# A change to a kernel

A Trainium2 kernel in raw Bass. Each change is traced through the code before it is run; then its result is given, and at the end why.

## The inputs

The reference program's inputs, by name, type and shape:

~~~text
x: float32 [8, 256, 256]
ctx_1024: float32 [8, 256, 256]
mask_BxSxS2_ik1: int32 [8, 256, 256]
L0_xattn_Wq: float32 [256, 256]
L0_xattn_bq: float32 [256]
L0_xattn_Wk: float32 [256, 256]
L0_xattn_bk: float32 [256]
L0_xattn_Wv: float32 [256, 256]
L0_xattn_bv: float32 [256]
L0_xattn_Wo: float32 [256, 256]
L0_xattn_bo: float32 [256]
L0_ffn_router_W: float32 [256, 8]
L0_ffn_router_b: float32 [8]
L0_ffn_W1: float32 [8, 256, 1024]
L0_ffn_b1: float32 [8, 1024]
L0_ffn_W2: float32 [8, 1024, 256]
L0_ffn_b2: float32 [8, 256]
L1_xattn_w_q: float32 [1024, 256]
L1_xattn_w_k: float32 [1024, 256]
L1_xattn_w_v: float32 [1024, 256]
L1_xattn_w_o: float32 [256, 1024]
L1_ffn_gate_w: float32 [8, 256]
L1_ffn_w1: float32 [8, 1024, 256]
L1_ffn_w2: float32 [8, 256, 1024]
L1_ffn_w3: float32 [8, 1024, 256]
L2_ffn_CB: float32 [256, 256]
L2_ffn_SCB: float32 [256]
L2_ffn_bias: float32 [256]
L3_xattn_Wq: float32 [256, 256]
L3_xattn_bq: float32 [256]
L3_xattn_Wk: float32 [256, 256]
L3_xattn_bk: float32 [256]
L3_xattn_Wv: float32 [256, 256]
L3_xattn_bv: float32 [256]
L3_ffn_w1: float32 [1024, 256]
L3_ffn_conv_w: float32 [1024, 1, 3]
L3_ffn_conv_b: float32 [1024]
L3_ffn_w2: float32 [256, 1024]
~~~

## The kernel

This version passes the check below. Parts that the changes do not touch are left out, as marked.

~~~python
from contextlib import ExitStack, contextmanager
import concourse.bass as bass
from concourse import mybir
F32 = mybir.dt.float32
F32R = mybir.dt.float32r
BF16 = mybir.dt.bfloat16
I32 = mybir.dt.int32
U32 = mybir.dt.uint32
ALU = mybir.AluOpType
ACT = mybir.ActivationFunctionType
AX = mybir.AxisListType
P = 128
B, S, D = 8, 256, 256
DK = D // P
TT = B * S // P
TB = S // P
H = 16
D0, D1 = D // H, 64
# ... lines 19 to 21 left out
NEG = -float(2 ** 100)
# ... lines 23 to 40 left out
def attention0(nc, top, x, xt, io, consts, router, load_consts, make_consts):
    G, NG, W = 4, H // 4, 32
    U = H // 2
    HB = P // D0
    HALF, ROWS = P // 2, 3 * D0
    AHEAD = U + 1
    PARTS = ((0, 0, 1), (0, 1, 0))
    LAND = 16 * len(PARTS[0]) * DK
    ST, SC, OB, MB = 0, 2, 4, 6
    with top.stage() as ctx:
# ... lines 51 to 53 left out
        wo = sb("wo", [P, NG, D])
# ... lines 55 to 58 left out
        neg, negT = sb("neg", [P, 3, TB, S], BF16), sb("negT", [P, 3, TB, S], BF16)
        part = sb("part", [P, 2, 2, DK, S], F32R)
        qs, ks = sb("qs", [P, 3, U, S], F32R), sb("ks", [P, 3, U, S], F32R)
# ... lines 62 to 66 left out
        recip, wide = sb("recip", [P, NG * TB * G]), sb("wide", [P, NG * TB * G, W])
        oraw, onorm = sb("oraw", [P, NG, S]), sb("onorm", [P, NG, S])
        rw, logits, xs = router
        xn0, xn1 = sb("xn0", [P, TB, D]), sb("xn1", [P, TB, D])
        st0, st1 = sb("st0", [P, TB, 6]), sb("st1", [P, TB, 6])
        mv0, mv1 = sb("mv0", [P, TB, 2]), sb("mv1", [P, TB, 2])
        half, ve, guess, square, rstd0, rstd1 = (sb(n, [P, TB]) for n in ("half", "ve", "guess", "square", "rstd0", "rstd1"))
        ps = ctx.enter_context(nc.psum_tensor("a0_ps", [P, 8, 512], F32))
        O = ps[:, OB:OB + 2, :].rearrange("p a (c n) -> p (a c) n", c=2)
        (q_in, k_in, v_in, out_in, ctx_in0, ctx_in1, mask_in, set_done, ones_set, q_proj, k_proj, v_proj, q_high, k_high, q_low, k_low,
         q_stacked, v_out, neg_ready, s_ready, max_done, mt_ready, mhi_done, mlo_done, mrow_landed, st_ready,
         exp_done, pv_done, o_out, sums_ready, l_ready, recip_done, wide_done, norm_done, wo_ready, resid_done,
         x_in0, x_in1, half_set, parts_done, stats0, stats1, root_chain, root0, root1, norm0, norm1, turned0, turned1,
         out0, out1, routed, logits_out, stored, ident_in, consts_in, consts_made) = (
             top.semaphore("a0_" + n) for n in (
                 "q_in", "k_in", "v_in", "out_in", "ctx_in0", "ctx_in1", "mask_in", "set_done", "ones_set", "q_proj", "k_proj", "v_proj",
                 "q_high", "k_high", "q_low", "k_low", "q_stacked", "v_out", "neg_ready", "s_ready", "max_done",
                 "mt_ready", "mhi_done", "mlo_done", "mrow_landed", "st_ready", "exp_done", "pv_done", "o_out",
                 "sums_ready", "l_ready", "recip_done", "wide_done", "norm_done", "wo_ready", "resid_done",
                 "x_in0", "x_in1", "half_set", "parts_done", "stats0", "stats1", "root_chain", "root0", "root1", "norm0", "norm1",
                 "turned0", "turned1", "out0", "out1", "routed", "logits_out", "stored", "ident_in", "consts_in", "consts_made"))
        k_stacked = top.for_indirect("a0_k_stacked")
        ctx_in, x_in = (ctx_in0, ctx_in1), (x_in0, x_in1)
        block = ctx.enter_context(nc.Block())
        def is_batch(b):
            return 0 <= b < B
        def is_unit(m):
# ... lines 94 to 99 stand in the diff
                    for j in range(DK):
                        engine.dma_start((qs, ks)[w][j * HALF + t * D0:j * HALF + (t + 1) * D0, b % 3, :, :].bitcast(F32),
                                         part[:, n, w, j, :].bitcast(F32)).then_inc((q_stacked, k_stacked)[w], 16)
        steps = range(-3 * U, B * U + U + 5)
        @block.sync
        def _(sp):
            def load_ctx(b):
                sp.wait_ge(v_proj, b - 1)
                sp.dma_start(ctxT[:, b % 2, :, :], io["ctxT"][b].rearrange("(k p) s -> p k s", p=P)
                             ).then_inc(ctx_in[b % 2], 16)
            def load_mask(b):
                if b >= 1:
                    sp.wait_ge(neg_ready, b)
                sp.dma_start(mask[:, :, :], io["mask"][b].rearrange("(t p) s -> p t s", p=P)).then_inc(mask_in, 16)
                sp.dma_start(maskT[:, :, :], io["maskT"][b].rearrange("(t p) s -> p t s", p=P)).then_inc(mask_in, 16)
            def stack(b):
                if b >= 3:
                    sp.wait_ge(st_ready, (b - 2) * U)
                sp.wait_ge(q_high, b + 1)
                to_stack(sp, 0, 0, b)
                sp.wait_ge(q_low, b + 1)
                to_stack(sp, 0, 1, b)
                if b >= 1:
                    sp.wait_ge(k_high, b + 1)
                    to_stack(sp, 1, 0, b)
                    sp.wait_ge(k_low, b + 1)
                    to_stack(sp, 1, 1, b)
            def shift_rows(b):
                sp.wait_ge(mlo_done, b + 1)
                for n in range(2):
                    for j in range(2):
                        row = j * HALF + ROWS + n
                        sp.dma_start(qs[row:row + 1, b % 3, :, :].bitcast(F32), mpart[j * U:(j + 1) * U, n, :].bitcast(F32)
# ... lines 133 to 147 left out
            sp.dma_start(wo[:, :, :], io["a0_wo"].rearrange("k p n -> p k n")).then_inc(out_in, 16)
# ... lines 149 to 167 left out
        def _(pe):
            def project(w, which, src, done):
                for c in range(DK):
                    for k in range(DK):
                        mm = pe.matmul(ps[:, MB + which, c * S:(c + 1) * S], w[:, k, c * P:(c + 1) * P], src[k],
                                       start=(k == 0), stop=(k == DK - 1))
                mm.then_inc(done, 1)
            def queries(b):
# ... lines 176 to 178 left out
                if b >= 4:
                    pe.wait_ge(resid_done, b - 3)
# ... lines 181 to 188 left out
            def values(b):
                pe.wait_ge(k_low, b + 1)
                if b == 0:
                    pe.wait_ge(v_in, 16 * 2)
                if b >= 3:
                    pe.wait_ge(norm_done, 2 * (b - 2))
                for t in range(TB):
                    for k in range(DK):
                        mm = pe.matmul(ps[:, MB + 1, t * S:(t + 1) * S], ctxT[:, b % 2, k, t * P:(t + 1) * P], wv[:, k, :],
                                       start=(k == 0), stop=(k == DK - 1))
                mm.then_inc(v_proj, 1)
            def shut(first, which, b):
                for j in range(2):
                    for t in range(TB):
                        pe.matmul(ps[:, first + j, t * S:(t + 1) * S], consts["identb"][:, :], which[:, b % 3, t, :],
                                  start=(t == 0), stop=False, skip_group_check=True)
            def pairs(first, left, right, rows, b, u, opens):
                for t in range(TB):
                    for j in range(2):
                        r = slice(j * HALF, j * HALF + rows)
                        mm = pe.matmul(ps[:, first + j, t * S:(t + 1) * S], left[r, b % 3, u, t * P:(t + 1) * P],
                                       right[r, b % 3, u, :], start=opens and t == 0, stop=True, skip_group_check=True)
                return mm
            def scores(k):
                m = k + AHEAD
                if k == 0:
                    pe.wait_ge(max_done, AHEAD)
# ... lines 216 to 226 stand in the diff
                    elif m >= 2:
                        pe.wait_ge(max_done, m - 1)
                    if m % U == 0:
                        pe.wait_ge(q_stacked, (m // U + 1) * LAND)
                        pe.wait_ge(k_stacked, (m // U + 1) * LAND)
                    pairs(bank(m), qs, ks, ROWS, m // U, m % U, True).then_inc(s_ready, 1)
# ... lines 233 to 239 stand in the diff
                    pe.wait_ge(o_out, 2 * (b - 1) + 1)
                for t in range(TB):
                    mm = pe.transpose(ps[0:H, OB, t * P:(t + 1) * P], top_s[:, t, :, :].rearrange("p j u -> p (j u)"),
                                      consts["ident"][:, :])
                mm.then_inc(mt_ready, 1)
            def weigh(b, n):
                pe.wait_ge(exp_done, b * U + (2 * n + 2))
                if n == 0:
                    pe.wait_ge(v_out, b + 1)
                    pe.wait_ge(mlo_done, b + 1)
                    if b == 0:
                        pe.wait_ge(ones_set, 2)
                    else:
                        pe.wait_ge(recip_done, b)
                if n == NG // 2 and b >= 1:
                    pe.wait_ge(o_out, 2 * b)
                if n == NG // 2:
                    pe.wait_ge(out0, min(b + 4, B))
                    if b >= 2:
                        pe.wait_ge(logits_out, b - 1)
                for t in range(TB):
                    for g in range(G):
                        mm = pe.matmul(O[W * g:W * (g + 1), n, :], V[:, b % 3, t, G * n + g, :],
                                       pT[:, n % 2, g, t, :], start=(t == 0), stop=(t == TB - 1))
                mm.then_inc(pv_done, 1)
            def turn_sums(b):
                if b + 1 < B:
                    pe.wait_ge(mlo_done, b + 2)
                pe.wait_ge(o_out, b * 2 + 2)
                for n in range(NG):
                    for t in range(TB):
                        c = (n % 2 * TB + t) * P
                        mm = pe.transpose(ps[:, OB + n // 2, c:c + P], oraw[:, n, t * P:(t + 1) * P],
                                          consts["ident"][:, :])
                mm.then_inc(sums_ready, 1)
            def spread_sums(b):
                made = min(b + 4, B)
                pe.wait_ge(wide_done, b + 1)
                pe.wait_ge(q_low, made)
                pe.wait_ge(k_low, made)
                if b + 3 >= B:
                    pe.wait_ge(v_out, B)
                for c in range(2):
                    for n in range(2):
                        for t in range(TB):
                            g0 = ((2 * c + n) * TB + t) * G
                            mm = pe.transpose(ps[:, MB + c, (n * TB + t) * P:(n * TB + t + 1) * P],
                                              wide[:, g0:g0 + G, :].rearrange("p g w -> p (g w)"),
                                              consts["ident"][:, :])
                    mm.then_inc(l_ready, 1)
            def output(b, t):
                if b == 0 and t == 0:
                    pe.wait_ge(out_in, 16)
# ... lines 293 to 302 stand in the diff
                    for n in range(DK):
                        mm = pe.transpose(ps[:, OB + 1, n * S + t * P:n * S + (t + 1) * P], xn[:, t, n * P:(n + 1) * P],
                                          consts["ident"][:, :])
                mm.then_inc(done, 1)
            def route(b):
                pe.wait_ge(out1, b + 1)
                for t in range(TB):
                    for n in range(DK):
                        row = b * S + t * P
                        mm = pe.matmul(ps[:, OB + 1, t * E:(t + 1) * E], xt[:, n, row:row + P], rw[:, n, :],
                                       start=(n == 0), stop=(n == DK - 1))
                mm.then_inc(routed, 1)
            def rows_behind(i):
                pe.wait_ge(out0, min(i + 4, B))
                pe.wait_ge(recip_done, min(i, B))
                if i >= 3:
                    pe.wait_ge(logits_out, i - 2)
                turn_rows(i - 2, xn1, norm1, turned1)
            for k in steps:
                i, u = k // U, k % U
                scores(k)
                if u == 0 and is_batch(i + 2):
                    queries(i + 2)
                if u == 0 and is_batch(i - 1):
# ... lines 327 to 333 stand in the diff
                        pe.wait_ge(recip_done, i)
                    if i >= 3:
                        pe.wait_ge(logits_out, i - 2)
                    turn_rows(i + 3, xn0, norm0, turned0)
                if u == 3 and is_batch(i - 1):
                    spread_sums(i - 1)
                if i >= B and u == 3 and is_batch(i - 2):
                    rows_behind(i)
                if i >= B and u == (6 if i == B else 4) and is_batch(i - 2):
                    route(i - 2)
                if u in (2, 4, 6) and is_batch(i):
                    weigh(i, u // 2 - 1)
                if u in (4, 5) and is_batch(i - 1):
                    output(i - 1, u - 4)
                if i < B and u == 4 and is_batch(i - 2):
                    rows_behind(i)
                if i < B and u == 5 and is_batch(i - 2):
                    if i == 2:
                        pe.wait_ge(consts_in, consts["loads"])
# ... lines 353 to 359 stand in the diff
        @block.gpsimd
        def _(pool):
            pool.memset(half[:, :], -0.5).then_inc(half_set, 1)
            pool.memset(ks[:, :, :, :].bitcast(F32), 1.0).then_inc(set_done, 1)
            pool.wait_ge(half_set, 1)
            def widen(b):
                pool.wait_ge(recip_done, b + 1)
                if b >= 1:
                    pool.wait_ge(l_ready, b * 2)
                pool.tensor_copy(wide[:, :, :], recip[:, :].unsqueeze(2).to_broadcast([P, NG * TB * G, W])
                                 ).then_inc(wide_done, 1)
            step = chained(pool, root_chain)
            def root(b, mv, stats_done, rstd, normed, done):
                pool.wait_ge(stats_done, b + 1)
                if b >= 1:
                    pool.wait_ge(normed, TB * b)
                step(pool.tensor_scalar(ve[:, :], mv[:, :, 1], 1.0, EPS, ALU.mult, ALU.add))
                step(pool.tensor_tensor(guess[:, :], ve[:, :], half[:, :], ALU.pow))
                step(pool.tensor_tensor(square[:, :], guess[:, :], guess[:, :], ALU.mult))
                step(pool.tensor_tensor(ve[:, :], square[:, :], ve[:, :], ALU.mult))
                step(pool.tensor_scalar(ve[:, :], ve[:, :], -0.5, 1.5, ALU.mult, ALU.add))
                pool.tensor_tensor(rstd[:, :], guess[:, :], ve[:, :], ALU.mult).then_inc(done, 1)
                pool.wait_ge(done, b + 1)
            for i in range(-3, B + 2):
                if is_batch(i + 3):
                    root(i + 3, mv0, stats0, rstd0, norm0, root0)
                if is_batch(i - 1):
                    widen(i - 1)
                if is_batch(i - 1):
                    root(i - 1, mv1, stats1, rstd1, norm1, root1)
        @block.scalar
        def _(act):
# ... lines 392 to 394 left out
            act.dma_start(wq[:, :, :], io["a0_wq"].rearrange("k p n -> p k n")).then_inc(q_in, 16)
            act.dma_start(ctxT[:, 1, :, :], io["ctxT"][1].rearrange("(k p) s -> p k s", p=P)).then_inc(ctx_in[1], 16)
            def first_keys():
                act.wait_ge(set_done, 1)
                act.wait_ge(k_high, 1)
                to_stack(act, 1, 0, 0)
                act.wait_ge(k_low, 1)
                to_stack(act, 1, 1, 0)
            def rows_turned(b, ready, done):
                act.wait_ge(ready, b + 1)
                act.activation(xt[:, :, b * S:(b + 1) * S], ps[:, OB + 1, :].rearrange("p (k s) -> p k s", k=DK), ACT.Copy
                               ).then_inc(done, 1)
            def keep_logits(b):
                act.wait_ge(routed, b + 1)
                act.activation(logits[:, b * TB:(b + 1) * TB, :],
                               ps[:, OB + 1, 0:TB * E].rearrange("p (t e) -> p t e", t=TB), ACT.Copy).then_inc(logits_out, 1)
            def high(b, n, proj, done):
                act.wait_ge(proj, b + 1)
                if b >= 1:
                    act.wait_ge((q_stacked, k_stacked)[n], b * LAND)
                for c in range(DK):
                    a = act.activation(part[:, 0, n, c, :], ps[:, MB + n, c * S:(c + 1) * S], ACT.Identity,
                                       bias=bqk[:, n, c:c + 1])
                a.then_inc(done, 1)
            def exps(k):
                b, u = k // U, k % U
                act.wait_ge(st_ready, k + 1)
# ... lines 422 to 428 stand in the diff
                    act.wait_ge(mrow_landed, b * 64)
                act.mul(mpart[:, 0, :], ps[0:H, OB, 0:S], -1.0).then_inc(mhi_done, 1)
            for k in steps:
                i, u = k // U, k % U
                if is_unit(k):
                    exps(k)
                if u == 0 and is_batch(i + 2):
                    high(i + 2, 0, q_proj, q_high)
                if u == 1 and (i == -3 or i >= -1 and is_batch(i + 2)):
# ... lines 438 to 444 stand in the diff
                if u == (4 if i < B else 3) and is_batch(i - 2):
                    rows_turned(i - 2, turned1, out1)
                if u == (5 if i < B else 6 if i == B else 4) and is_batch(i - 2):
                    keep_logits(i - 2)
                if u == 6 and is_batch(i + 1):
                    split_maxima(i + 1)
        @block.vector
        def _(dve):
            count = [0]
            def statistics(b, st, mv, root_done, done):
                for t in range(TB):
                    dve.bn_stats(st[:, t, :], x[:, b * TB + t, :]).then_inc(parts_done, 1)
                count[0] += TB
                dve.wait_ge(parts_done, count[0])
                if b >= 1:
                    dve.wait_ge(root_done, b)
                for t in range(TB):
                    ins = dve.bn_aggr(mv[:, t, :], st[:, t, :])
                ins.then_inc(done, 1)
            def normalise_rows(b, mv, rstd, root_done, turned, xn, done):
                dve.wait_ge(root_done, b + 1)
                if b >= 1:
                    dve.wait_ge(turned, b)
                for t in range(TB):
                    dve.tensor_scalar(xn[:, t, :], x[:, b * TB + t, :], mv[:, t, 0:1], rstd[:, t:t + 1],
                                      ALU.subtract, ALU.mult).then_inc(done, 1)
            def prepare(b):
                dve.wait_ge(mask_in, b * 32 + 32)
                if b >= 3:
                    dve.wait_ge(st_ready, (b - 2) * U)
                dve.tensor_scalar(neg[:, b % 3, :, :], mask[:, :, :], 0.0, NEG, ALU.is_equal, ALU.mult)
                dve.tensor_scalar(negT[:, b % 3, :, :], maskT[:, :, :], 0.0, NEG, ALU.is_equal, ALU.mult
                                  ).then_inc(neg_ready, 1)
            def low(b, n, ready, done):
                dve.wait_ge(ready, b + 1)
                for c in range(DK):
                    a = dve.scalar_tensor_tensor(out=part[:, 1, n, c, :], in0=ps[:, MB + n, c * S:(c + 1) * S],
# ... lines 482 to 484 left out
            def add_bias(b):
# ... lines 486 to 490 left out
                dve.tensor_tensor(V[:, b % 3, :, :, 0:D0], ps[:, MB + 1, :].rearrange("p (t h w) -> p t h w", t=TB, h=H),
                                  bv[:, :].rearrange("p (h w) -> p h w", h=H).unsqueeze(1).to_broadcast([P, TB, H, D0]),
                                  ALU.add).then_inc(v_out, 1)
            def maximum(m):
# ... lines 495 to 497 left out
                if m:
                    dve.wait_ge(max_done, m)
                for j in range(2):
                    for t in range(TB):
                        a = dve.tensor_tensor_reduce(out=shut_s[:, j, t, :], in0=ps[:, bank(m) + j, t * S:(t + 1) * S],
                                                     in1=neg[:, m // U % 3, t, :], scale=1.0, scalar=2 * NEG,
                                                     op0=ALU.add, op1=ALU.max,
                                                     accum_out=top_s[:, t, j, m % U:m % U + 1])
                a.then_inc(max_done, 1)
            def split_maxima(b):
                dve.wait_ge(mhi_done, b + 1)
                dve.scalar_tensor_tensor(out=mpart[:, 1, :], in0=ps[0:H, OB, 0:S], scalar=-1.0, in1=mpart[:, 0, :],
                                         op0=ALU.mult, op1=ALU.subtract).then_inc(mlo_done, 1)
            def take_out(b, c):
                dve.wait_ge(pv_done, b * NG + 2 * c + 2)
                if b >= 1:
                    dve.wait_ge(norm_done, b * 2)
                    dve.wait_ge(sums_ready, b)
                dve.tensor_copy(oraw[:, 2 * c:2 * c + 2, :].rearrange("p a n -> p (a n)"), ps[:, OB + c, :]
                                ).then_inc(o_out, 1)
            def reciprocals(b):
                dve.wait_ge(sums_ready, b + 1)
                if b >= 1:
                    dve.wait_ge(wide_done, b)
                sums = ps[:, OB:OB + 2, :].rearrange("p a (n g w) -> p (a n) g w", g=G, w=W)[:, :, :, D0]
                dve.reciprocal(recip[:, :].rearrange("p (a g) -> p a g", g=G), sums).then_inc(recip_done, 1)
            def normalise(b):
# ... lines 525 to 539 stand in the diff
                    if (k + AHEAD) % U == 0:
                        dve.wait_ge(neg_ready, (k + AHEAD) // U + 1)
                    maximum(k + AHEAD)
                if u == 0 and is_batch(i + 2):
                    low(i + 2, 0, q_high, q_low)
                if u == 0 and is_batch(i + 3):
                    dve.wait_ge(x_in[(i + 3) % 2], 16 * ((i + 3) // 2 + 1))
                    statistics(i + 3, st0, mv0, root0, stats0)
                if i == -3 and u == 0:
                    dve.wait_ge(ident_in, 16)
                    make_consts(dve, consts_made, False)
                    dve.wait_ge(consts_made, 2)
                if i == 1 and u == 4:
                    dve.wait_ge(consts_in, consts["loads"])
                    make_consts(dve, consts_made, True)
                if u == 2 and is_batch(i + 3):
                    normalise_rows(i + 3, mv0, rstd0, root0, turned0, xn0, norm0)
                if i == -3 and u == 3:
                    dve.wait_ge(k_in, 16 * 2)
                    low(0, 1, k_high, k_low)
                if i == -2 and u == 1:
                    dve.memset(V[:, :, :, :, :], 0.0).then_inc(ones_set, 1)
                    dve.wait_ge(ones_set, 1)
                    dve.memset(V[:, :, :, :, D0:D0 + 1].rearrange("p s t h w -> p (s t) h w"), 1.0).then_inc(ones_set, 1)
                if u == (4 if i < B else 2) and is_batch(i - 2):
                    if i >= 3:
                        dve.wait_ge(stored, 16 * (i - 2))
                    normalise_rows(i - 2, mv1, rstd1, root1, turned1, xn1, norm1)
                if u == 1 and is_batch(i - 1):
                    reciprocals(i - 1)
                if u == 1 and i >= -1 and is_batch(i + 2):
                    low(i + 2, 1, k_high, k_low)
                if u == (2 if i < 0 else 5) and is_batch(i + 2):
                    prepare(i + 2)
                if u == 3 and is_batch(i - 1):
# ... lines 575 to 583 stand in the diff
                    split_maxima(i + 1)
                if u == 7 and is_batch(i + 2):
                    add_bias(i + 2)
                if u == 7 and is_batch(i):
                    take_out(i, 1)
def split_weights(nc, ctx, io, spare):
    H64 = H * D1
    names = ("wq", "wk", "wv", "wo")
    shapes = ([P, DK, H64], [P, DK, H64], [P, DK, H64], [P, H64 // P, D])
    high = [ctx.enter_context(nc.sbuf_tensor("a1_%s_high" % n, s, F32R)) for n, s in zip(names, shapes)]
    low = [ctx.enter_context(nc.sbuf_tensor("a1_%s_low" % n, s, F32R)) for n, s in zip(names, shapes)]
    raw = [spare[:, n, :] for n in range(2)]
    FIRST = 4
    def beside(pool, i, loaded, made):
        def load(n):
            if n >= 2:
                pool.wait_ge(made, 4 * (n - 1))
            pool.dma_start(raw[n % 2].rearrange("p (a n) -> p a n", a=shapes[n][1]),
                           io["a1_" + names[n]].rearrange("k p n -> p k n")).then_inc(loaded, 16)
        if i in (1, 2):
            load(i - 1)
        if FIRST <= i < FIRST + 16:
            n, step = divmod(i - FIRST, 4)
            cols = slice(step // 2 * H64, (step // 2 + 1) * H64)
            h, l = (t[:, :, :].rearrange("p a n -> p (a n)")[:, cols] for t in (high[n], low[n]))
            if step == 0:
                pool.wait_ge(loaded, 16 * (n + 1))
# ... lines 611 to 646 left out
def attention1(nc, top, x, xt, io, consts, weights, ys, dest, share, router, kept, load_projections):
    U, W = H // 2, D1
    TRI = S + P
    SCORE, SHARE, TURN, VALUE, OUT = 2, 3, 4, 5, 10
    PASSES = ((0, 0), (1, 0), (0, 1))
    QK, OB, SB, TB_ = 0, 1, 2, 6
    AHEAD, BEHIND, ROUTE = U - 3, 2 * U + 7, 3 * U + 3
    rw, logits, xs = router
    with top.stage() as ctx:
# ... lines 656 to 658 left out
        wq, wk, wv, wo = ((h[:, :, :], l[:, :, :]) for h, l in zip(high, low))
# ... lines 660 to 672 left out
        ps = ctx.enter_context(nc.psum_tensor("a1_ps", [P, 8, 512], F32))
        o_ps = ps[:, TB_:TB_ + 2, TRI:TRI + P]
        (ctx_in0, ctx_in1, src_high, src_split, qk_proj, v_proj, qk_high, qk_low,
         v_out, s_ready, max_done, bias_done, exp_done, recip_done, shares_done, t_ready, t_out0, t_out1, pv_done,
         o_high, o_low, wo_ready, resid_done, half_set, added, parts_done, stats2, stats3, root_chain, root2, root3,
         norm2, norm3, turned2, turned3, out2, out3, routed, logits_out, stored, projections_in) = (
             top.semaphore("a1_" + n) for n in (
                 "ctx_in0", "ctx_in1", "src_high", "src_split",
                 "qk_proj", "v_proj", "qk_high", "qk_low", "v_out", "s_ready",
                 "max_done", "bias_done", "exp_done", "recip_done", "shares_done", "t_ready", "t_out0", "t_out1",
                 "pv_done", "o_high", "o_low", "wo_ready", "resid_done", "half_set", "added", "parts_done", "stats2",
# ... lines 684 to 689 left out
        def is_batch(b):
            return 0 <= b < B
# ... lines 692 to 721 left out
        def _(pe):
# ... lines 723 to 742 left out
            def output(m):
                t, c0 = m // 4 % TB, m % 4 * 2
                pe.wait_ge(o_low, upto(m // U * U + c0 + 1))
                if m % U == 0 and m >= U:
                    pe.wait_ge(resid_done, m // U)
                for c in (c0, c0 + 1):
                    mm = three(ps[:, OB, t * S:(t + 1) * S],
                               [[a[:, m // U % 2 * U + c, t * P:(t + 1) * P]] for a in o], [[w[:, c, :]] for w in wo],
                               start=(c == 0), stop=(c == U - 1))
                mm.then_inc(wo_ready, 1)
            def turn(u):
# ... lines 754 to 757 left out
                elif u == 1:
# ... lines 759 to 765 left out
            def scores(u):
                s = u % 2
                if u >= 2:
                    pe.wait_ge(exp_done, upto(u - 2, 4))
# ... lines 770 to 802 left out
            def project_values(u):
                slot, half = u // U % 2, u // 4 % 2
                if u >= 3:
                    pe.wait_ge(exp_done, upto(u - 3, 4))
# ... lines 807 to 811 left out
            def turn_rows(b, n, xn, normed, done):
                for t in range(TB):
                    pe.wait_ge(normed, TB * b + t + 1)
                    if n >= 5 and t == 0:
                        pe.wait_ge(exp_done, upto(min(n - 3, B * U - 2), 4))
# ... lines 817 to 820 left out
            def route(b, n):
                pe.wait_ge(out3, b + 1)
                pe.wait_ge(exp_done, upto(min(n - 3, B * U - 2), 4))
# ... lines 824 to 854 left out
        def _(act):
# ... lines 856 to 878 left out
            def exps(u):
# ... lines 880 to 885 left out
                for i in range(2):
                    for t in range(TB):
                        act.activation(prob[:, s, i, t * P:(P if t == 0 else TRI)],
                                       ps[:, SB + 2 * s + i, t * S:(t * S + P * (t + 1))], ACT.Exp,
                                       bias=bias[:, s, t, i:i + 1], scale=float(D1) ** -0.5,
                                       accum_out=total[:, s, t, i:i + 1]).then_inc(exp_done, 1)
# ... lines 892 to 923 left out
        def _(dve):
            count = [0]
# ... lines 926 to 931 left out
            def statistics(b, st, mv, before, until, root_done, done):
                dve.wait_ge(before, until)
                for t in range(TB):
                    dve.bn_stats(st[:, t, :], x[:, b * TB + t, :]).then_inc(parts_done, 1)
                count[0] += TB
                dve.wait_ge(parts_done, count[0])
                if b >= 1:
                    dve.wait_ge(root_done, b)
                for t in range(TB):
                    ins = dve.bn_aggr(mv[:, t, :], st[:, t, :])
                ins.then_inc(done, 1)
# ... lines 943 to 949 left out
            def out_parts(u):
                s, before = u % (2 * U), u - 2 * U
                dve.wait_ge(pv_done, upto(u))
                if before >= 0:
                    dve.wait_ge(wo_ready, upto(before // U * U + 4 + before % U // 2))
# ... lines 955 to 958 left out
            def residual(u):
                dve.wait_ge(wo_ready, upto(u))
                rows = x[:, u // U * TB:(u // U + 1) * TB, :]
                dve.tensor_tensor(rows, ps[:, OB, :].rearrange("p (t d) -> p t d", t=TB), rows, ALU.add
                                  ).then_inc(resid_done, 1)
# ... lines 964 to 968 left out
            def maxima(u):
                s = u % 2
                dve.wait_ge(s_ready, upto(u))
                if u >= 2:
                    dve.wait_ge(bias_done, upto(u - 2))
                    dve.wait_ge(exp_done, upto(u - 2, 4))
                for t in range(TB):
                    dve.tensor_reduce(top_s[:, s, t, :], ps[:, SB + 2 * s:SB + 2 * s + 2, t * S:t * S + P * (t + 1)], AX.X, ALU.max
                                      ).then_inc(max_done, 1)
                dve.wait_ge(max_done, upto(u, 2))
                dve.tensor_scalar(bias[:, s, :, :], top_s[:, s, :, :], -float(D1) ** -0.5, None, ALU.mult
# ... lines 980 to 986 left out
            def reciprocals(u):
                s = u % 2
                dve.wait_ge(exp_done, upto(u, 4))
# ... lines 990 to 1000 left out
            for n in steps:
# ... lines 1002 to 1021 left out
                if behind(n, 2 * U + 2) is not None:
                    b = behind(n, 2 * U + 2)
                    statistics(b, st3, mv3, resid_done, b + 1, root3, stats3)
# ... lines 1025 to 1081 left out
def chained(engine, sem):
    count = [0]
    def step(ins):
        count[0] += 1
        ins.then_inc(sem, 1)
        engine.wait_ge(sem, count[0])
    return step
def gates0(nc, top, logits, hot, weight, consts):
    with top.stage() as ctx:
# ... lines 1091 to 1102 left out
        def _(act):
            act.wait_ge(shifted, 1)
            act.activation(ex[:, :, :], lb[:, :, :], ACT.Exp).then_inc(exped, 1)
# ... lines 1106 to 1143 left out
def shares1(nc, top, logits, hot1, m1, m2, r1, r2, ctx):
# ... lines 1145 to 1149 left out
    def scalar_work(act):
        act.wait_ge(shifted, 1)
        act.activation(ex1[:, :, :], t1[:, :, :], ACT.Exp).then_inc(exped, 1)
        act.activation(ex2[:, :, :], t2[:, :, :], ACT.Exp).then_inc(exped, 1)
# ... lines 1154 to 1175 left out
def expert_weights(nc, ctx, tag, io, gated):
# ... lines 1177 to 1185 left out
    w["first"] = [nc.alloc_semaphore(name=tag + "first%d" % s) for s in range(2)]
    w["arrivals"] = [16 * (3 if gated else 4), 16 * (3 if gated else 2)]
    def load_first(sp, table, s):
# ... lines 1189 to 1194 left out
        elif s == 0:
# ... lines 1196 to 1200 left out
def dispatch(nc, top, tag, hots, dest, table, NT, order, consts, load_first, xs, weights, kept=None):
    with top.stage() as ctx:
# ... lines 1203 to 1242 left out
        def _(dve):
# ... lines 1244 to 1264 left out
            step(dve.tensor_scalar(base[:, :], base[:, :], float(P), None, ALU.mult))
# ... lines 1266 to 1276 left out
            dve.scalar_tensor_tensor(out=slot[:, :, :], in0=tile[:, :, :], scalar=-float(P), in1=destf[:, :, :],
# ... lines 1278 to 1347 left out
        py = ctx.enter_context(nc.psum_tensor(tag + "py", [P, 2, 512], F32))
# ... lines 1349 to 1527 left out
        py = ctx.enter_context(nc.psum_tensor(tag + "py", [P, 2, 512], F32))
# ... lines 1529 to 1746 left out
def middle(nc, top, x, kept, io, consts, w, ys, dest, weights):
    K = len(weights)
    TURN, AOUT, KV, QP, SC, KP, VP, TP = range(8)
    with top.stage() as ctx:
# ... lines 1751 to 1755 left out
        cbs, scale = sb("cbs", [P, DK, D]), sb("scale", [P, D])
# ... lines 1757 to 1768 left out
        ps = ctx.enter_context(nc.psum_tensor("m_ps", [P, 8, 512], F32))
        gathered = [top.for_indirect("m_gathered%d" % s) for s in range(2)]
        (cx_in0, cx_in1, half_set, scaled, added, parts_done, stats4, stats5, stats6, root_chain,
         root4, root5, root6, norm4, norm5, norm6, turned4, turned5, turned6, out4, out5, out6, kv_ready, kv_out,
         a_ready, resid4, biased, s_ready, resid5, q_ready, q_out, k_ready, k_out, v_ready, v_out, sc_ready, max_done,
         shift_done, exp_done, p_turned, p_out, recip_done, pv_ready, resid6, stats7, asum_done, sum_ready, wchain,
         w1_near, w2_near, w1_done, w2_done) = (top.semaphore("m_" + n) for n in (
             "cx_in0", "cx_in1", "half_set", "scaled", "added", "parts_done", "stats4", "stats5",
             "stats6", "root_chain", "root4", "root5", "root6", "norm4", "norm5", "norm6", "turned4", "turned5",
             "turned6", "out4", "out5", "out6", "kv_ready", "kv_out", "a_ready", "resid4", "biased", "s_ready",
             "resid5", "q_ready", "q_out", "k_ready", "k_out", "v_ready", "v_out", "sc_ready", "max_done",
             "shift_done", "exp_done", "p_turned", "p_out", "recip_done", "pv_ready", "resid6", "stats7", "asum_done",
# ... lines 1781 to 1784 left out
        def is_batch(b):
            return 0 <= b < B
# ... lines 1787 to 1847 left out
        def _(dve):
            count = [0]
# ... lines 1850 to 1859 left out
            def statistics(b, st, mv, before, until, root_done, done):
                dve.wait_ge(before, until)
                for t in range(TB):
                    dve.bn_stats(st[:, t, :], x[:, b * TB + t, :]).then_inc(parts_done, 1)
                count[0] += TB
                dve.wait_ge(parts_done, count[0])
                if b >= 1:
                    dve.wait_ge(root_done, b)
                for t in range(TB):
                    ins = dve.bn_aggr(mv[:, t, :], st[:, t, :])
                ins.then_inc(done, 1)
# ... lines 1871 to 1877 left out
            def maxima(b):
                dve.wait_ge(sc_ready, b + 1)
                dve.tensor_reduce(top_s[:, :], bank(SC), AX.X, ALU.max).then_inc(max_done, 1)
                dve.wait_ge(max_done, b + 1)
                if b >= 1:
                    dve.wait_ge(exp_done, TB * b)
                dve.tensor_scalar(shift[:, :], top_s[:, :], -float(D) ** -0.5, None, ALU.mult).then_inc(shift_done, 1)
# ... lines 1885 to 1891 left out
            def residual6(b):
                dve.wait_ge(exp_done, TB * (b + 1))
# ... lines 1894 to 1902 left out
            def last_statistics(b):
                dve.wait_ge(resid6, TB * (b + 1))
                for t in range(b * TB, (b + 1) * TB):
                    dve.bn_stats(w["stats"][:, t, :], x[:, t, :]).then_inc(stats7, 1)
# ... lines 1907 to 1931 left out
            dve.tensor_scalar(scale[:, :], w["scb"][:, :], 1.0 / 127.0, None, ALU.mult).then_inc(scaled, 1)
            dve.wait_ge(scaled, 1)
            dve.tensor_tensor(cbs[:, :, :], w["cb"][:, :, :], scale[:, :].unsqueeze(1).to_broadcast([P, DK, D]), ALU.mult
# ... lines 1935 to 1966 left out
        def _(pe):
# ... lines 1968 to 2019 left out
            def scores(b):
# ... lines 2021 to 2023 left out
                if b >= 1:
                    pe.wait_ge(exp_done, TB * b)
                for t in range(TB):
                    for k in range(DK):
                        mm = pe.matmul(bank(SC)[:, t, :], qT[:, k, t * P:(t + 1) * P], kT[:, b, k, :],
                                       start=(k == 0), stop=(k == DK - 1))
                mm.then_inc(sc_ready, 1)
            def turn_shares(b):
                pe.wait_ge(exp_done, TB * (b + 1))
# ... lines 2033 to 2093 left out
        def _(act):
# ... lines 2095 to 2097 left out
            def key_values(b):
# ... lines 2099 to 2101 left out
                act.activation(kv[:, b % 3, :, :], bank(KV), ACT.Copy, scale=1.0 / S).then_inc(kv_out, 1)
# ... lines 2103 to 2111 left out
            def exps(b):
# ... lines 2113 to 2116 left out
                for t in range(TB):
                    act.activation(pr[:, t, :], bank(SC)[:, t, :], ACT.Exp, bias=shift[:, t:t + 1],
                                   scale=float(D) ** -0.5, accum_out=l[:, t:t + 1]).then_inc(exp_done, 1)
# ... lines 2120 to 2153 left out
def bit_ffn(nc, top, x, ident, consts, w, out):
    BANKS = 3
    with top.stage() as ctx:
# ... lines 2157 to 2163 left out
        amax, amaxc, rec, qs, qr = (sb(n, [P, TB]) for n in ("amax", "amaxc", "rec", "qs", "qr"))
# ... lines 2165 to 2175 left out
        (pads_set, magic_set, comb, rooted, xn_done, prep, q1_done, q2_done, x_turned, x_high, x_low, h_ready, y0_done, y1_done,
         y2_done, silu_done, s_turned, red_done, s1_done, sq_done, q_turned, sqT_out, o_ready, resid_done, stored) = (
             top.semaphore("f3_" + n) for n in (
                 "pads_set", "magic_set", "comb", "rooted", "xn_done", "prep", "q1_done", "q2_done",
                 "x_turned", "x_high", "x_low", "h_ready", "y0_done", "y1_done", "y2_done", "silu_done", "s_turned",
                 "red_done", "s1_done", "sq_done", "q_turned", "sqT_out", "o_ready", "resid_done", "stored"))
# ... lines 2182 to 2190 left out
        def is_batch(n):
            return 0 <= n < B
# ... lines 2193 to 2195 left out
        def _(sp):
            with sp.Fori(0, B) as b:
                sp.wait_ge(resid_done, 2 * b + 2)
# ... lines 2199 to 2202 left out
        def _(dve):
# ... lines 2204 to 2230 left out
            def token_scale(pair, b, k):
                if k == 0:
                    dve.wait_ge(xn_done, upto(pair, 2 * b + 1, 2))
                    ins = dve.tensor_reduce(amax[:, :], xn[:, :, :], AX.X, ALU.max, apply_absolute_value=True)
                else:
                    dve.wait_ge(prep, upto(pair, 5 * b + k - 1, 5))
                if k == 1:
                    ins = dve.tensor_scalar(amaxc[:, :], amax[:, :], 1e-5, None, ALU.max)
                if k == 2:
                    ins = dve.reciprocal(rec[:, :], amaxc[:, :])
                if k == 3:
                    ins = dve.tensor_scalar(qs[:, :], rec[:, :], 127.0, None, ALU.mult)
                if k == 4:
                    ins = dve.tensor_scalar(qr[:, :], amaxc[:, :], 1.0 / 127.0, None, ALU.mult)
                ins.then_inc(prep, 1)
# ... lines 2246 to 2264 left out
            def tile_scale(pair, b, t, k):
# ... lines 2266 to 2279 left out
                if k == 4:
                    if i >= TB:
                        dve.wait_ge(resid_done, upto(pair, i - TB, TB))
# ... lines 2283 to 2288 left out
            def residual(pair, b, t):
# ... lines 2290 to 2293 left out
                dve.scalar_tensor_tensor(out=xs, in0=po[:, 0:D], scalar=sqr[:, t:t + 1], in1=xs,
                                         op0=ALU.mult, op1=ALU.add).then_inc(resid_done, 1)
# ... lines 2296 to 2316 left out
        def _(act):
# ... lines 2318 to 2320 left out
            def rounded(pair, b):
                for t in range(TB):
# ... lines 2323 to 2325 left out
                    act.activation(q1[:, t, :], xn[:, t, :], ACT.Identity, bias=magic[:, 0:1], scale=qs[:, t:t + 1]
# ... lines 2327 to 2332 left out
            def middle_tap(pair, b, f):
# ... lines 2334 to 2337 left out
                act.activation(y[:, f, :], ph[:, f % BANKS, 1:S + 1], ACT.Identity, bias=cb[:, f:f + 1],
                               scale=cwu[:, f, 1:2]).then_inc(y0_done, 1)
# ... lines 2340 to 2383 left out
        def _(pe):
# ... lines 2385 to 2421 left out
            def product(pair, b, t):
                i = TB * b + t
                pe.wait_ge(sqT_out, upto(pair, i, TB))
                if i >= 1:
                    pe.wait_ge(resid_done, upto(pair, i - 1, TB))
# ... lines 2427 to 2511 left out
def lay_out(i):
# ... lines 2513 to 2517 left out
    def padded(a):
        out = np.zeros(a.shape[:-1] + (H, 32), np.float32)
        out[..., :D0] = a.reshape(a.shape[:-1] + (H, D0))
# ... lines 2521 to 2526 left out
    for n in "qk":
        io["a0_w" + n] = io["a0_w" + n].reshape(D, H // 2, 2, D0).transpose(0, 2, 3, 1).reshape(DK, P, D)
    io["a0_bqk"] = np.stack([f["L0_xattn_b" + n].reshape(H // 2, 2, D0).transpose(2, 0, 1).reshape(P, DK)
                             for n in "qk"], 1)
    io["a0_bv"] = rows(f["L0_xattn_bv"])
    wo = padded(f["L0_xattn_Wo"])
    wo[:, 0, D0] = f["L0_xattn_bo"]
    io["a0_wo"] = t(wo.reshape(D, H * 32)).reshape(H * 32 // P, P, D)
# ... lines 2535 to 2569 left out
~~~

## The check

Each version is built for the chip and then run in the instruction-level simulator with its race detector on. The run must end, and the outputs must be finite and agree with the reference within bounds. A version can fail by a data race, a semaphore race, a deadlock, NaN or inf, wrong values, a read of memory that it has not written, or a refusal by the build. The simulator fills memory that was never written with NaN and refuses most reads of bytes that still belong to an earlier tile.

## Change 1, to the kernel above

~~~diff
--- before.py
+++ after.py
@@ -94,6 +94,10 @@
             return 0 <= m < B * U
         def bank(m):
             return ST if m < AHEAD and m % 2 else SC
+        def turned_bank(k):
+            return SC if k + AHEAD >= B * U and k % 2 else ST
+        def out_bank(b, t):
+            return MB + (t if b == B - 1 else 0)
         def to_stack(engine, w, n, b):
             for t, which in enumerate(PARTS[w]):
                 if which == n:
@@ -216,11 +220,14 @@
                 if is_unit(k):
                     if k % U == 0:
                         pe.wait_ge(neg_ready, k // U + 1)
-                    if k >= 1:
+                    if k + AHEAD >= B * U:
+                        pe.wait_ge(max_done, B * U)
+                        pe.wait_ge(exp_done, k - 1)
+                    elif k >= 1:
                         pe.wait_ge(exp_done, k)
                     if k == 0:
                         pe.wait_ge(consts_made, 2)
-                    shut(ST, negT, k // U)
+                    shut(turned_bank(k), negT, k // U)
                 if is_unit(m):
                     if m >= AHEAD:
                         pe.wait_ge(max_done, m)
@@ -233,7 +240,7 @@
                 if is_unit(k):
                     if k % U == 0:
                         pe.wait_ge(mrow_landed, (k // U + 1) * 64)
-                    pairs(ST, ks, qs, ROWS + 2, k // U, k % U, False).then_inc(st_ready, 1)
+                    pairs(turned_bank(k), ks, qs, ROWS + 2, k // U, k % U, False).then_inc(st_ready, 1)
             def turn_maxima(b):
                 pe.wait_ge(max_done, b * U + U)
                 if b >= 1:
@@ -293,10 +300,9 @@
                 if t == 0:
                     pe.wait_ge(norm_done, b * 2 + 2)
                 for n in range(NG):
-                    mm = pe.matmul(ps[:, MB, t * S:(t + 1) * S], onorm[:, n, t * P:(t + 1) * P], wo[:, n, :],
+                    mm = pe.matmul(ps[:, out_bank(b, t), t * S:(t + 1) * S], onorm[:, n, t * P:(t + 1) * P], wo[:, n, :],
                                    start=(n == 0), stop=(n == NG - 1))
-                if t == TB - 1:
-                    mm.then_inc(wo_ready, 1)
+                mm.then_inc(wo_ready, 1)
             def turn_rows(b, xn, normed, done):
                 for t in range(TB):
                     pe.wait_ge(normed, TB * b + t + 1)
@@ -327,7 +333,7 @@
                     turn_sums(i - 1)
                 if u == 1 and (i == -3 or i >= -1 and is_batch(i + 2)):
                     keys(max(i + 2, 0))
-                if u == (2 if i < 0 else 3) and is_batch(i + 3):
+                if u == (2 if i < -1 else 5 if i < 0 else 3) and is_batch(i + 3):
                     if i == -3:
                         pe.wait_ge(ident_in, 16)
                     if i >= 1:
@@ -353,7 +359,7 @@
                     route(i - 2)
                 if u == 6 and is_batch(i + 1):
                     turn_maxima(i + 1)
-                if u == 7 and is_batch(i + 2):
+                if u == (1 if i == -2 else 7) and is_batch(i + 2):
                     values(i + 2)
                 if u == 7 and is_batch(i):
                     weigh(i, NG - 1)
@@ -422,7 +428,7 @@
                 if k >= 4:
                     act.wait_ge(pv_done, k // 2 - 1)
                 act.activation(pT[:, u // 2 % 2, 2 * (u % 2):2 * (u % 2) + 2, :, :].rearrange("p j t n -> p j (t n)"),
-                               ps[:, ST:ST + 2, :], ACT.Exp, scale=float(D0) ** -0.5).then_inc(exp_done, 1)
+                               ps[:, turned_bank(k):turned_bank(k) + 2, :], ACT.Exp, scale=float(D0) ** -0.5).then_inc(exp_done, 1)
             def split_maxima(b):
                 act.wait_ge(mt_ready, b + 1)
                 if b >= 1:
@@ -438,7 +444,7 @@
                     if i == -3:
                         act.wait_ge(k_in, 16 * 2)
                     high(max(i + 2, 0), 1, k_proj, k_high)
-                if u == (2 if i < 0 else 3) and is_batch(i + 3):
+                if u == (2 if i < -1 else 5 if i < 0 else 3) and is_batch(i + 3):
                     rows_turned(i + 3, turned0, out0)
                 if i == -3 and u == 3:
                     first_keys()
@@ -525,15 +531,29 @@
                 for c in range(2):
                     dve.wait_ge(l_ready, b * 2 + c + 1)
                     if b >= 1:
-                        dve.wait_ge(wo_ready, b)
+                        dve.wait_ge(wo_ready, TB * b)
                     dve.tensor_tensor(onorm[:, 2 * c:2 * c + 2, :].rearrange("p a n -> p (a n)"),
                                       oraw[:, 2 * c:2 * c + 2, :].rearrange("p a n -> p (a n)"), ps[:, MB + c, :],
                                       ALU.mult).then_inc(norm_done, 1)
             def residual(b):
-                dve.wait_ge(wo_ready, b + 1)
+                dve.wait_ge(wo_ready, TB * (b + 1))
                 xs = x[:, b * TB:(b + 1) * TB, :]
                 dve.tensor_tensor(xs, ps[:, MB, :].rearrange("p (t d) -> p t d", t=TB), xs, ALU.add
                                   ).then_inc(resid_done, 1)
+            def last_rows():
+                b = B - 1
+                for t in range(TB):
+                    dve.wait_ge(wo_ready, TB * b + t + 1)
+                    dve.tensor_tensor(x[:, b * TB + t, :], ps[:, out_bank(b, t), t * S:(t + 1) * S], x[:, b * TB + t, :], ALU.add
+                                      ).then_inc(resid_done, 1)
+                    dve.wait_ge(resid_done, b + t + 1)
+                    dve.bn_stats(st1[:, t, :], x[:, b * TB + t, :]).then_inc(parts_done, 1)
+                count[0] += TB
+                dve.wait_ge(parts_done, count[0])
+                dve.wait_ge(root1, b)
+                for t in range(TB):
+                    ins = dve.bn_aggr(mv1[:, t, :], st1[:, t, :])
+                ins.then_inc(stats1, 1)
             for k in steps:
                 i, u = k // U, k % U
                 if is_unit(k + AHEAD):
@@ -575,9 +595,11 @@
                     normalise(i - 1)
                 if u == 4 and is_batch(i):
                     take_out(i, 0)
-                if u == 5 and is_batch(i - 1):
+                if u == 5 and is_batch(i - 1) and i < B:
                     residual(i - 1)
-                if u == 6 and is_batch(i - 1):
+                if u == 5 and i == B:
+                    last_rows()
+                if u == 6 and is_batch(i - 1) and i < B:
                     dve.wait_ge(resid_done, i)
                     statistics(i - 1, st1, mv1, root1, stats1)
                 if u == 6 and is_batch(i + 1):
~~~

### Trace

1. Hunks in order.
 - Helpers: `turned_bank(k)` gives SC (PSUM banks 2, 3) for odd k >= 55, else ST (banks 0, 1). `out_bank(b, t)` gives bank 6, or 6 + t for b = 7.
 - `scores`: waits on `max_done` and `exp_done` change for k >= 55; `shut` and `pairs` use `turned_bank(k)`.
 - `output`: bank choice, and `wo_ready` rises once per t.
 - PE `turn_rows(2, xn0)` moves from i=-1,u=2 to u=5 (bank 5, `norm0`, `turned0`).
 - PE `values(0)` moves from k=-9 to k=-15 (bank 7, `ctxT` slot 0, `v_proj`).
 - ACT: `exps` reads `turned_bank(k)`; `rows_turned(2)` moves to u=5.
 - DVE: `wo_ready` thresholds are doubled; `last_rows` replaces `residual(7)` and `statistics(7, st1, ...)`, touching `x`, `st1`, `mv1`, `resid_done`, `parts_done`, `stats1`.

2. Turned banks at the tail. U=8, AHEAD=9, B*U=64.
 - k=54 gives 63 < 64, so ST is used with `pe.wait_ge(exp_done, 54)`.
 - k=55 is odd and takes SC. Can a maximum still be reading SC? `bank(m)` is SC for every m >= 9, and the last reader is `maximum(63)`. `pe.wait_ge(max_done, B * U)` asks for 64, which is that unit's increment, so it closes.
 - k=56 writes ST after `exp_done` 55, so `exps(54)`, the last ST reader, has finished.
 - k=57 writes SC after `exp_done` 56, which is `exps(55)`.
 - k=63 writes SC after `exp_done` 62, which is `exps(61)`.
 Each write follows the read two units back in the same pair of banks. The neighbouring exps reads the other pair, so PE and ACT never share a bank there.

3. Does `exps(k)` read the same banks, after the write? `ps[:, turned_bank(k):turned_bank(k) + 2, :]` follows `act.wait_ge(st_ready, k + 1)`, and `pairs(turned_bank(k), ...)` increments `st_ready`. `shut` starts with `start=(t == 0)` in each bank, so its written bits are cleared over that bank before the accumulating `pairs`. The groups use disjoint columns, and the Trainium skill (PSUM) says a matmul without that flag overwrites where the bit is clear and adds where it is set. Columns of t=1 are overwritten by `shut`, then added to by `pairs`. Values are the same as in ST.

4. Can the new `max_done` 64 wait stall? PE at k=55 needs `maximum(63)`, at the head of DVE step 54. That needs `s_ready` 64 from `scores(54)`, already issued. DVE step 53 holds `residual(5)`, waiting on `wo_ready` 12 from PE `output(5, 1)` in step 53. All producers precede PE step 55. No cycle.

5. What relied on the stronger `exp_done` k wait? `weigh(7, n)` carries its own `pe.wait_ge(exp_done, b * U + (2 * n + 2))`: 58, 60, 62, 64. The `pT` slot is guarded by `act.wait_ge(pv_done, k // 2 - 1)`; for k=63 that is 30, from `weigh(7, 1)` at u=4. Neither leans on the loosened wait.

6. `wo_ready` counts. Each batch now gives 2. `normalise(b)` waits 2b, meaning all outputs up to b-1, as the former b meant. `residual(b)` waits 2(b+1): b=0 waits 2, b=6 waits 14. `last_rows` waits 15 then 16, with b=7, TB=2. PE is the sole incrementer in the printed lines and matmuls complete in program order (Trainium skill, TensorE), so each threshold has one meaning.

7. Output of the last batch. `output(7, 0)` writes bank 6 columns 0:256; `output(7, 1)` writes bank 7 columns 256:512. Is bank 7 still being read by `normalise(7)` for c=1? `pe.wait_ge(norm_done, b * 2 + 2)` is 16 and covers both c. Keys and values are finished by then, since `spread_sums(7)` waited on `k_low` 8 and `v_out` 8 before writing those banks. While DVE reads bank 6 for t=0, PE writes bank 7, so there is no collision. `last_rows` reads `ps[:, out_bank(b, t), t * S:(t + 1) * S]`, the same bank and columns. One PSUM input and one SBUF input of shape [128, 256] are legal on DVE. For b < 7, both t go to bank 6 and `residual` reads bank 6 after both, as printed.

8. `resid_done`. Residuals 0..6 give 7, since `i < B` stops at i=7. In `last_rows`, `dve.wait_ge(resid_done, b + t + 1)` is 8 for t=0 and 9 for t=1, matching the two increments. `bn_stats` therefore reads finished rows of `x`. The total rises from 8 to 9; the printed PE wait is `b - 3`, at most 4. Left-out lines of this stage could name it, and show nothing either way.

9. `parts_done`, `stats1`, `mv1`. Before i=8 there are 16 increments from the first statistics and 14 from the second, 30 in all; `count[0]` becomes 32 and two `bn_stats` supply it. `mv1` is overwritten after `dve.wait_ge(root1, b)`, which is 7, so pool `root(6)` has read it. DVE `normalise_rows(6, mv1, ...)` sits at i=8,u=2, before u=5. `stats1` reaches 8, which pool `root(7)` awaits. The removed `statistics(7)` call loses no wait: `resid_done` and `root1` both reappear. k=69 lies inside `steps`, which ends at 76.

10. `turn_rows(2)` at k=-3. It reads `xn0` after `norm0` 5 and 6, given by DVE at i=-1,u=2. Bank 5 was last read by `rows_turned(1)` at ACT i=-2,u=2. What orders that? DVE `low(1, 0)` waits `q_high` 2 from ACT at i=-1,u=0, behind `rows_turned(1)`, and precedes the `norm0` increment. Next, `turn_rows(3)` at i=0,u=3 must follow `rows_turned(2)`, now at ACT k=-3. `norm0` for batch 3 comes at DVE i=0,u=2 after `low(2, 0)`, which needs `q_high` 3 from ACT k=0, behind k=-3. ACT is strict FIFO and a later activation follows the earlier one, so the bank is free. `normalise_rows(3)` waits `turned0` 3, given at k=-3. `weigh(0, 2)` waits `out0` 4 before touching bank 5. `turn_maxima(0)` at k=-2 uses bank 4 only.

11. Cycle check for that move: DVE between k=-6 and k=-3 waits on `turned0` only for 2, given at k=-14, and on nothing from `out0`. ACT at k=-3 waits `turned0` 3, issued by PE in the same step; `split_maxima(0)` comes at k=-2 on both sides. PE at k=-3 first waits `max_done` 5, from DVE k=-4. It closes.

12. `values(0)` at k=-15. Bank 7 held the keys of batch 0. `pe.wait_ge(k_low, b + 1)` is 1, from DVE i=-3,u=3, after ACT's `k_high`; both readers are done. No other PE work uses bank 7 until `keys(1)` at k=-7: `queries(0)` uses bank 6, `turn_rows(1)` bank 5, `scores(-9)` SC. `add_bias(0)` stays at DVE k=-9; its opening waits and the body of `keys` are left out, but values still come before `keys(1)` as before. `load_ctx(2)` waits `v_proj` 1, and `keys(0)` at i=-3 precedes it on PE, so slot 0 is free then.

13. Could `v_in` depend on PE work between k=-15 and k=-9? The load of `wv` is left out. `stack(0)` on sync needs only `q_high` and `q_low` 1, fed by `queries(0)` at k=-16, before the wait. `shift_rows(0)` needs `mlo_done` 1, which would have blocked the old place too. Printed lines give no cycle.

14. Weighing: no fault was met. The riskiest new access is the `shut` of k=55 into SC, closed by `pe.wait_ge(max_done, B * U)` with `exp_done` k-1 for the pairs that follow. Remaining doubt lies in left-out readers of `v_in` ordering and `resid_done`. The forecast is a pass.

Verdict before the run: it passes the check (chance of passing: 87 in 100).

### Result

The version passed the check. It also gave the right result on a Trainium2 chip.

## Why change 1 passed

A near version failed with a data race:

~~~text
PsumBankConflict: PSUM bank conflict (core 0): DVE READ(a0_ps) and the earlier PE WRITE(a0_ps) both use PSUM bank 6, partitions 0-31, and nothing orders them: the earlier instruction is PE instruction #1412 and engine DVE is only synchronized with PE instructions through #1408.
Prior Instruction I-2128 :  PE Matmult out=[dt.float32@a0_ps_set+3328:[[4096, 128], [1, 256]]] in=[dt.float32@a0_wo_set+768:[[1024, 128], [1, 256]], dt.float32@a0_onorm_set+896:[[1024, 128], [1, 128]]] start_tensor_calc=False stop_tensor_calc=True tile_size=(128, 128) tile_position=(0, 0)  update:S[a0_wo_ready]++1
[cut]
~~~

From that version to this one:

~~~diff
--- before.py
+++ after.py
@@ -97,4 +97,6 @@
         def turned_bank(k):
             return SC if k + AHEAD >= B * U and k % 2 else ST
+        def out_bank(b, t):
+            return MB + (t if b == B - 1 else 0)
         def to_stack(engine, w, n, b):
             for t, which in enumerate(PARTS[w]):
@@ -299,5 +301,5 @@
                     pe.wait_ge(norm_done, b * 2 + 2)
                 for n in range(NG):
-                    mm = pe.matmul(ps[:, MB, t * S:(t + 1) * S], onorm[:, n, t * P:(t + 1) * P], wo[:, n, :],
+                    mm = pe.matmul(ps[:, out_bank(b, t), t * S:(t + 1) * S], onorm[:, n, t * P:(t + 1) * P], wo[:, n, :],
                                    start=(n == 0), stop=(n == NG - 1))
                 mm.then_inc(wo_ready, 1)
@@ -543,5 +545,5 @@
                 for t in range(TB):
                     dve.wait_ge(wo_ready, TB * b + t + 1)
-                    dve.tensor_tensor(x[:, b * TB + t, :], ps[:, MB, t * S:(t + 1) * S], x[:, b * TB + t, :], ALU.add
+                    dve.tensor_tensor(x[:, b * TB + t, :], ps[:, out_bank(b, t), t * S:(t + 1) * S], x[:, b * TB + t, :], ALU.add
                                       ).then_inc(resid_done, 1)
                     dve.wait_ge(resid_done, b + t + 1)
~~~

The easiest place to break was the last batch's split residual. In `last_rows`, DVE waits for 15 on `wo_ready`, so it starts on t=0 while PE may still run the four matmuls of `output(7, 1)`. `MB + (t if b == B - 1 else 0)` puts t=0 in bank 6 and t=1 in bank 7, so the two engines use different banks. Bank 7 is free by then: `pe.wait_ge(norm_done, b * 2 + 2)` requires 16, so both reads of `normalise(7)` are finished.

The near version kept both halves in `ps[:, MB, t * S:(t + 1) * S]`. The message's output offset 3328 is 6 × 512 + 256, which is t=1 in bank 6. Instruction #1412 is the fourth matmul of that half (`wo` offset 768 is n=3). DVE was ordered only through #1408, the end of t=0. The columns are disjoint, yet the bank is shared. The PSUM page of the Trainium skill states the rule that decides this, and the message reports it: unordered engines must not share a bank × quadrant.

The kernel before the change also held both halves in bank 6, but raised `wo_ready` only after t=1, and `residual` waited for that. For b < 7, the wait for `TB * (b + 1)` does the same now. The near version was not run on a chip.

The trace in hindsight. The forecast was right. Step 7 decided it: with DVE on bank 6 and PE on bank 7, "there is no collision". The near run confirms the danger it tested.

Step 11 is false in "`max_done` 5, from DVE k=-4". `maximum(k + AHEAD)` gives 5 with `maximum(4)`, at k=-5. The conclusion stands, since that is earlier still.

Step 14 ranks the `shut` of k=55 as riskiest, whereas the near failure lay in the split output that step 7 had closed.

Step 13 rested on the left-out load of `wv`, and steps 8 and 12 partly on left-out lines. The pass settles the cycle doubt about `v_in` and the doubt about `resid_done` for the simulator; the correct chip result agrees.

To carry over. When a wait on a PSUM result is split so that one engine reads the first half while PE still writes the second, check that the halves lie in different banks, since disjoint columns do not suffice, and that the extra bank's former readers have finished.
